# A change to a kernel

A Trainium2 kernel in raw Bass. Each change is traced through the code before it is run; then its result is given, and at the end why.

## The inputs

From the reference program:

~~~python
kernel_name = 'mk_gnn_ffn_d1_gnn_r8_29a998'
~~~

The reference program's inputs, by name, type and shape:

~~~text
x: float32 [6250, 512]
src: int32 [100000]
dst: int32 [100000]
edge_attr_20: float32 [100000, 20]
edge_attr_3: float32 [100000, 3]
edge_weight: float32 [100000]
L0_gnn_W_in2f_s: float32 [128, 128]
L0_gnn_W_in2f_v: float32 [128, 128]
L0_gnn_Wf1: float32 [20, 128]
L0_gnn_bf1: float32 [128]
L0_gnn_Wf2: float32 [128, 768]
L0_gnn_bf2: float32 [768]
L0_gnn_W1_s: float32 [256, 128]
L0_gnn_W1_v: float32 [256, 128]
L0_gnn_W2_s: float32 [128, 128]
L0_gnn_W2_v: float32 [128, 128]
L0_ffn_Wa: float32 [3, 160, 160]
L0_ffn_ba: float32 [3, 160]
L0_ffn_Ws: float32 [3, 160, 160]
L0_ffn_bs: float32 [3, 160]
~~~

## The kernel

This version passes the check below. Parts that the changes do not touch are left out, as marked.

~~~python
from contextlib import ExitStack
import numpy as np
import concourse.bass as bass
from concourse import mybir
F32 = mybir.dt.float32
BF16 = mybir.dt.bfloat16
F16 = mybir.dt.float16
I32 = mybir.dt.int32
ALU = mybir.AluOpType
ACT = mybir.ActivationFunctionType
AX = mybir.AxisListType
N = 6250
E = 100000
C = 128
D = 4 * C
NRBF = 20
P = 125
TPG = 4
GE = TPG * P
NG = E // GE
NT = N // P
WIN = 48
MAXP = (N + WIN - 1) // WIN
NP = N + WIN
# ... lines 25 to 32 left out
LOWS = 1 << LOW_BITS
HIGHS = ((N - 1) >> (BUCKET_BITS + LOW_BITS)) + 1
SRC, RCUT, UNIT, DST = C, C + 1, C + 2, C + 5
ROW = C + 6
class Steps:
    def __init__(self, sem, ahead=0):
        self.sem, self.ahead = sem, ahead
    def start(self, eng):
        if self.ahead:
            eng.sem_inc(self.sem, self.ahead)
    def wait(self, eng, step):
        eng.wait_ge(self.sem, step + 1 + self.ahead)
    def wait_apart(self, eng, step, passed):
        self.wait(eng, step)
        eng.sem_inc(passed, 1)
class Item:
    def __init__(self, g, it, slot, use, total):
        self.g, self.it, self.slot, self.use, self.total = g, it, slot, use, total
        self.first = isinstance(g, int) and g == 0
        self.fresh = isinstance(g, int) and g < 4
    def later(self, n):
        if isinstance(self.g, int) and self.g + n >= self.total:
# ... lines 55 to 60 stand in the diff
    for s in range(lead):
        body(item(k, 0, s, total))
    turns = (total - lead - reach) // 4
    with eng.Fori(0, turns) as i:
        for s in range(4):
            body(item(k, i, s + lead, total))
    for s in range(total - lead - 4 * turns):
        body(item(k, turns, s + lead, total))
def alloc(nc, ctx):
    def sb(name, shape, dt=F32):
        return ctx.enter_context(nc.sbuf_tensor(name, shape, dt))
    def ps(name, shape, dt=F32):
        return ctx.enter_context(nc.psum_tensor(name, shape, dt))
    def sem(name):
        return ctx.enter_context(nc.semaphore(name))
    return sb, ps, sem
def setup_and_nodes(nc, a, keep):
    with ExitStack() as ctx:
        sb, ps, sem = alloc(nc, ctx)
# ... lines 80 to 103 left out
        ident = keep["ident"]
# ... lines 105 to 108 left out
        s_w = sem("s_w")
# ... lines 110 to 134 left out
        def _(sp):
# ... lines 136 to 143 left out
            def load(tile):
                nxt = tile.later(4)
                if nxt:
                    normed.wait(sp, tile.it)
                    sp.dma_start(x_t[:, tile.slot, :], a["x"][bass.ds(nxt.g * P, P), :]).then_inc(s_x[tile.slot], 16)
            over(sp, 0, NT, 4, load)
        @block.gpsimd
        def _(pool):
            pool.memset(ident[:, :], 0.0).then_inc(s_id, 1)
# ... lines 153 to 155 left out
            pool.iota(keep["win_iota_int"][:, :], pattern=[[1, WIN]], base=0, channel_multiplier=0).then_inc(s_win, 1)
# ... lines 157 to 162 left out
            pool.iota(keep["row_iota_int"][:, :], pattern=[[1, C]], base=0, channel_multiplier=0).then_inc(s_win, 1)
            pool.iota(keep["part_iota_int"][:, :], pattern=[[0, 1]], base=0, channel_multiplier=1).then_inc(s_win, 1)
            pool.iota(keep["ends_iota_int"][:, :, :], pattern=[[GE - 1, 2], [GE, NG]], base=0, channel_multiplier=0).then_inc(s_win, 1)
# ... lines 166 to 180 left out
            pool.tensor_tensor(rsq[:, 0, :], rsq[:, 0, :], rsq[:, 1, :], ALU.add).then_inc(s_sq, 1)
            pool.wait_ge(s_sq, 2)
            pool.tensor_tensor(rsq[:, 0, :], rsq[:, 0, :], rsq[:, 2, :], ALU.add).then_inc(s_sq, 1)
            pool.wait_ge(s_ready, 32)
        @block.scalar
        def _(act):
            act.dma_start(wf2_raw[:, :], a["Wf2"][:, 0:D]).then_inc(s_w, 16)
            act.dma_start(bf2_raw[:, :], a["bf2"][:, 0:D].to_broadcast([P, D])).then_inc(s_w, 16)
            act.dma_start(w1_raw[:, 0:2, :], a["W1_s"].rearrange("(f h) c -> f h c", h=2)).then_inc(s_w, 16)
            act.dma_start(w1_raw[:, 2:4, :], a["W1_v"].rearrange("(f h) c -> f h c", h=2)).then_inc(s_w, 16)
            act.dma_start(w2_raw[:, 0, :], a["W2_s"]).then_inc(s_w, 16)
            act.dma_start(w2_raw[:, 1, :], a["W2_v"]).then_inc(s_w, 16)
            copied.start(act)
            for s in range(4):
                act.sem_inc(s_rows_out[s], 16)
            act.wait_ge(s_w_in, 32)
            nc.scalar.mul(w_in_s[:, :, :], w_in[:, :, :], RC).then_inc(s_setup, 1)
            act.wait_ge(s_w, 16 * 6)
# ... lines 199 to 204 left out
            def roots(tile):
                var.wait(act, tile.it)
                nc.scalar.activation(std[:, tile.slot:tile.slot + 1], mv[:, tile.slot, 1:2], ACT.Sqrt,
                                     bias=eps[:, 0:1]).then_inc(root.sem, 1)
            def body(tile):
# ... lines 210 to 214 left out
                act.dma_start(a["table"][bass.ds(tile.g * P, P), :], rows[:, tile.slot, :]).then_inc(s_rows_out[tile.slot], 16)
            def copy(tile):
                turned.wait(act, tile.it)
                projected.wait(act, tile.it - 4)
                nc.scalar.copy(xT[:, tile.slot, :, :], psT[tile.slot][:, :, :]).then_inc(copied.sem, 1)
# ... lines 220 to 228 left out
        def _(pe):
# ... lines 230 to 233 left out
            def turn(tile):
                normed.wait(pe, tile.it)
                copied.wait(pe, tile.it - 4)
                for b in range(4):
                    part = xn[:, tile.slot, 0:C] if b == 0 else xn[:, tile.slot, C + b - 1:C + b - 1 + 3 * C - 2:3]
                    last = nc.tensor.transpose(psT[tile.slot][:, b, :], part, ident[0:P, 0:P])
                last.then_inc(turned.sem, 1)
            def body(tile):
# ... lines 242 to 245 left out
                for b in range(4):
                    last = nc.tensor.matmul(psR[tile.slot][:, b, :], xT[:, tile.slot, b, :],
                                            w_in_s[:, min(b, 1), :], start=True, stop=True)
                last.then_inc(projected.sem, 1)
# ... lines 250 to 252 left out
        def _(dve):
            chain = [0]
            def link(ins):
                chain[0] += 1
                ins.then_inc(s_v, 1)
# ... lines 258 to 269 left out
            def moments(tile):
                dve.wait_ge(s_x[tile.slot], tile.use * 16 + 16)
# ... lines 272 to 282 left out
            def body(tile):
# ... lines 284 to 288 left out
                dve.wait_ge(s_rows_out[tile.slot], tile.use * 16 + 16)
# ... lines 290 to 306 left out
def count_edges(nc, a, keep):
    with ExitStack() as ctx:
        sb, ps, sem = alloc(nc, ctx)
# ... lines 310 to 348 left out
        def _(pe):
            counted.start(pe)
            def count(gr):
                hot_made.wait(pe, gr.it)
                stored.wait(pe, gr.it - 4)
                for t in range(TPG):
                    last = nc.tensor.matmul(ps_c[gr.slot][:, t * LOWS:(t + 1) * LOWS], high_hot[gr.slot][:, t, :],
                                            low4[gr.slot][:, t, :], start=True, stop=True)
                last.then_inc(counted.sem, 1)
# ... lines 358 to 364 left out
        def _(dve):
            chain = [0]
            def link(ins):
                chain[0] += 1
                ins.then_inc(s_v, 1)
# ... lines 370 to 394 left out
            nc.vector.tensor_reduce(row_total[:, :], total[:, :], AX.X, ALU.add).then_inc(s_row, 1)
# ... lines 396 to 400 left out
            for j in range(LOWS):
                ins = nc.vector.scalar_tensor_tensor(out=ended[:, :, :], in0=keep["ends_iota"][0:HIGHS, :, :], scalar=end[:, j:j + 1],
# ... lines 403 to 405 left out
            ins.then_inc(s_ended, 1)
# ... lines 407 to 414 left out
            nc.vector.tensor_scalar(keep["base"][:, :], ps_base[0:1, 0:NG], float(BUCKET), None, ALU.mult)
# ... lines 416 to 422 left out
def place_edges(nc, a, keep):
    with ExitStack() as ctx:
        sb, ps, sem = alloc(nc, ctx)
        fT = [sb(f"fT{s}", [NRBF + 1, GE]) for s in range(4)]
# ... lines 427 to 459 left out
        def _(sp):
            sp.wait_ge(s_ones, 1)
            def load(gr):
                spread_out.wait(sp, gr.it - 4)
                sp.dma_start(fT[gr.slot][0:NRBF, :], a["edge_attr_20"][:, bass.ds(gr.g * GE, GE)]).then_inc(s_f[gr.slot], 16)
# ... lines 465 to 476 left out
        def _(act):
            hidden_read.start(act)
            nc.scalar.preload_act_table_set("natural_log_exp_and_others")
            def body(gr):
# ... lines 481 to 484 left out
                if not gr.fresh:
                    act.wait_ge(s_out[gr.slot], gr.use * 64)
                nc.scalar.activation(rows[gr.slot][:, :, 0:C], ps_h[c][:, :, :], ACT.Relu).then_inc(hidden_read.sem, 1)
# ... lines 488 to 490 left out
                nc.scalar.activation(b[:, :, :], b[:, :, :], ACT.Ln, scale=0.5, bias=keep["half"][0:P, 0:1]).then_inc(log_made.sem, 1)
            over(act, 0, NG, 2, body, lead=4)
        @block.tensor
        def _(pe):
            spread_out.start(pe)
            looked.start(pe)
            def spread(gr):
                pe.wait_ge(s_f[gr.slot], gr.use * 16 + 16)
# ... lines 499 to 505 left out
                for i, out in enumerate((ps_key[gr.slot % 2], ps_high[gr.slot % 2])):
                    for t in range(TPG):
                        last = nc.tensor.matmul(out[:, t * P:(t + 1) * P], keys4[gr.slot][:, t, i:i + 1].to_broadcast([P, C]),
                                                keep["ident16"][0:P, 0:P], start=True, stop=True)
                last.then_inc(spread_out.sem, 1)
            def look_up(gr):
                high_made.wait(pe, gr.it)
                picked_made.wait(pe, gr.it - 1)
                for t in range(TPG):
                    last = nc.tensor.matmul(ps_look[:, t * LOWS:(t + 1) * LOWS], high_T[gr.slot % 2][:, t * P:(t + 1) * P],
                                            keep["places"][:, :, bass.ds(gr.g * TPG + t, 1)].rearrange("p l a -> p (l a)"),
                                            start=True, stop=True)
                last.then_inc(looked.sem, 1)
# ... lines 519 to 525 left out
        def _(dve):
            for st in (keys_made, high_made, ranked, picked_made, row_made):
                st.start(dve)
            for s in range(4):
                ins = nc.vector.memset(fT[s][:, :], 1.0)
            ins.then_inc(s_ones, 1)
            def keys(gr):
                spread_out.wait(dve, gr.it - 4)
                nc.vector.tensor_copy(keyf[gr.slot][:, :], keep["keys"][:, bass.ds(gr.g * TPG, TPG), 0]).then_inc(keyf_made.sem, 1)
                nc.vector.tensor_copy(keys4[gr.slot][:, :, :], keep["keys"][:, bass.ds(gr.g * TPG, TPG), :]).then_inc(keys_made.sem, 1)
            def from_psum(gr):
# ... lines 537 to 543 left out
                for t in range(TPG):
                    ins = nc.vector.scalar_tensor_tensor(out=same[c][:, t, :], in0=ps_key[c][0:P, t * P:(t + 1) * P],
                                                         scalar=keyf[gr.slot][:, t:t + 1], in1=keep["earlier"][0:P, 0:P],
                                                         op0=ALU.is_equal, op1=ALU.mult, accum_out=rank[c][:, t:t + 1])
                ins.then_inc(ranked.sem, 1)
            def to_row(gr):
                c = gr.slot % 2
                looked.wait(dve, gr.it)
                nc.vector.tensor_tensor(picked[c][:, :, :], ps_look[:, 0:TPG * LOWS].rearrange("p (t l) -> p t l", l=LOWS),
                                        keep["low_hot"][:, bass.ds(gr.g * TPG, TPG), :], ALU.mult).then_inc(picked_made.sem, 1)
                picked_made.wait(dve, gr.it)
                nc.vector.tensor_reduce(first_of[c][:, :], picked[c][:, :, :], AX.X, ALU.add).then_inc(first_made.sem, 1)
                log_made.wait(dve, gr.it)
                r = rows[gr.slot]
                nc.vector.tensor_tensor(r[:, :, 0:C], r[:, :, 0:C], size[c][:, :, :], ALU.add)
                nc.vector.tensor_copy(r[:, :, C:ROW], keep["edge"][:, bass.ds(gr.g * TPG, TPG), :])
                ranked.wait(dve, gr.it)
                first_made.wait(dve, gr.it)
                nc.vector.tensor_tensor(place[gr.slot][:, :], first_of[c][:, :], rank[c][:, :], ALU.add).then_inc(row_made.sem, 1)
            keys(item(0, 0, 0, NG))
            keys(item(0, 0, 1, NG))
            from_psum(item(0, 0, 0, NG))
# ... lines 566 to 572 left out
def sum_edges(nc, a, keep):
    with ExitStack() as ctx:
        sb, ps, sem = alloc(nc, ctx)
# ... lines 576 to 580 left out
        cut = [sb(f"cut{s}", [P, TPG, 4]) for s in range(2)]
        eq = sb("eq", [P, TPG, WIN])
        vu = sb("vu", [P, TPG, 3, C])
        dot2 = sb("dot2", [P, TPG, C])
        dot = [sb(f"dot{s}", [P, TPG, C]) for s in range(2)]
# ... lines 586 to 596 stand in the diff
        s_base = sem("s_base")
        s_zero = sem("s_zero")
        s_zero_v = sem("s_zero_v")
        h_turned = Steps(sem("h_turned"), 2)
        h_done = Steps(sem("h_done"), 2)
# ... lines 602 to 611 left out
        sum_made = Steps(sem("sum_made"), 16)
        sum_copied = Steps(sem("sum_copied"), 2)
        out_made = Steps(sem("out_made"), 2)
        added = Steps(sem("added"), 1)
        block = ctx.enter_context(nc.Block())
        def passes(eng):
            return eng.Fori(0, eng.value_load(keep["passes"][0:1, 0:1], min_val=1, max_val=MAXP))
        @block.sync
        def _(sp):
            by_group = a["sorted"].rearrange("(g p t) r -> p g (t r)", p=P, t=TPG)
            with passes(sp) as k:
                def load(gr):
                    sum_made.wait(sp, (gr.it - 4) * TPG + 3)
                    sp.dma_start(rows[gr.slot][:, :, :].rearrange("p t r -> p (t r)"),
                                 by_group[:, bass.ds(gr.g, 1), :].rearrange("p a r -> p (a r)")).then_inc(s_rows[gr.slot], 16)
                over(sp, k, NG, 3, load)
        @block.gpsimd
        def _(pool):
            nc.gpsimd.memset(keep["node_sums"][:, 2:4, :], 0.0).then_inc(s_zero, 1)
            pool.wait_ge(s_zero, 1)
            dot_made.start(pool)
            def wait(steps, step):
                steps.wait_apart(pool, step, s_gate)
            with passes(pool) as k:
                def gather(gr):
                    wait(msg_made, (gr.it - 4) * TPG + 3)
                    pool.wait_ge(s_rows[gr.slot], gr.use * 16 + 16)
                    pool.sem_inc(s_gate, 1)
                    pool.tensor_copy(dst4[gr.slot][:, :], rows[gr.slot][:, :, DST]).then_inc(dst_made.sem, 1)
                    wait(dst_made, gr.it)
                    for t in range(TPG):
                        pool.indirect_dma_start(got[gr.slot][:, t, :, :].rearrange("p b c -> p (b c)"), None, a["table"],
                                                bass.IndirectOffsetOnAxis(ap=dst4[gr.slot][:, t:t + 1], axis=0)
                                                ).then_inc(s_got[gr.slot], 16)
                def dots(gr):
                    wait(vu_made, gr.it)
                    wait(msg_made, (gr.it - 2) * TPG + 3)
                    pool.tensor_tensor(dot2[:, :, :], vu[:, :, 0, :], vu[:, :, 1, :], ALU.add).then_inc(dot_half.sem, 1)
                    wait(dot_half, gr.it)
                    pool.tensor_tensor(dot[gr.slot % 2][:, :, :], dot2[:, :, :], vu[:, :, 2, :], ALU.add).then_inc(dot_made.sem, 1)
                g0 = item(k, 0, 0, NG)
# ... lines 653 to 662 left out
        def _(act):
            vu_made.start(act)
            h_done.start(act)
            sum_copied.start(act)
            with passes(act) as k:
                def copy_hidden(gr):
                    h_turned.wait(act, gr.it)
                    w_made.wait(act, (gr.it - 2) * TPG + 3)
                    nc.scalar.copy(hT[gr.slot % 2][:, :], ps_h[:, 0:GE]).then_inc(h_done.sem, 1)
                def turn(gr):
                    act.wait_ge(s_got[gr.slot], gr.use * 64 + 64)
                    act.wait_ge(s_rows[gr.slot], gr.use * 16 + 16)
                    dot_made.wait(act, gr.it - 1)
                    for t in range(TPG):
                        for i in range(3):
# ... lines 678 to 687 stand in the diff
                def body(gr):
                    nxt = gr.later(1)
# ... lines 690 to 700 stand in the diff
            w_made.start(pe)
            sum_made.start(pe)
            out_made.start(pe)
            with passes(pe) as k:
                def hidden(gr):
                    pe.wait_ge(s_rows[gr.slot], gr.use * 16 + 16)
                    h_done.wait(pe, gr.it - 1)
                    for t in range(TPG):
                        last = nc.tensor.transpose(ps_h[:, t * P:(t + 1) * P], rows[gr.slot][:, t, 0:C], keep["ident"][0:P, 0:P])
                    last.then_inc(h_turned.sem, 1)
# ... lines 711 to 718 left out
                def add_up(slot, it, t):
                    msg_made.wait(pe, it * TPG + t)
                    if t == 0:
                        hot_made.wait(pe, it)
                        sum_copied.wait(pe, it - 2)
                    m, o, acc = msg[t], hot[slot % 2], ps_sum[slot % 2]
                    for b, cols, hots in ((0, slice(0, 1), slice(0, 1)), (1, slice(2, 5), slice(1, 4)),
                                          (2, slice(1, 2), slice(0, 1)), (3, slice(5, 6), slice(0, 1)),
                                          (4, slice(6, 7), slice(0, 1)), (5, slice(7, 8), slice(0, 1))):
                        last = nc.tensor.matmul(acc[:, cols, :].rearrange("p b w -> p (b w)"), m[:, b, :],
                                                o[:, t, hots, :].rearrange("p b w -> p (b w)"),
# ... lines 730 to 746 stand in the diff
                    for t in range(TPG):
                        weights(gr, t)
                        if t >= 2:
                            add_up(gr.slot, gr.it, t - 2)
                        elif not gr.first:
# ... lines 752 to 763 stand in the diff
                s.start(dve)
            nc.vector.memset(keep["node_sums"][:, 0:2, :], 0.0).then_inc(s_zero_v, 1)
            dve.wait_ge(s_zero_v, 1)
            dve.wait_ge(s_zero, 1)
            with passes(dve) as k:
                def numbers(gr):
                    dve.wait_ge(s_rows[gr.slot], gr.use * 16 + 16)
# ... lines 771 to 774 left out
                    nc.vector.tensor_tensor(col[c][:, :], r[:, :, SRC], keep["base_all"][:, bass.ds(gr.g, 1)].to_broadcast([P, TPG]),
                                            ALU.subtract).then_inc(num_made.sem, 1)
                def one_hots(gr):
                    num_made.wait(dve, gr.it)
                    nc.vector.tensor_tensor(eq[:, :, :], keep["win_iota"][:, :].unsqueeze(1).to_broadcast([P, TPG, WIN]),
                                            col[gr.slot % 2][:, :].unsqueeze(2).to_broadcast([P, TPG, WIN]),
                                            ALU.is_equal).then_inc(eq_made.sem, 1)
                def scale_hots(gr):
                    eq_made.wait(dve, gr.it)
                    sum_made.wait(dve, (gr.it - 2) * TPG + 3)
                    c = gr.slot % 2
                    nc.vector.tensor_tensor(hot[c][:, :, :, :], eq[:, :, :].unsqueeze(2).to_broadcast([P, TPG, 4, WIN]),
                                            cut[c][:, :, :].unsqueeze(3).to_broadcast([P, TPG, 4, WIN]),
                                            ALU.mult).then_inc(hot_made.sem, 1)
                def add_bias(gr, t):
                    w_made.wait(dve, gr.it * TPG + t)
                    msg_made.wait(dve, gr.it * TPG + t - 2)
                    nc.vector.tensor_tensor(wb[t % 2][:, :, :], ps_w[t][:, :, :], keep["bias"][:, :, :],
                                            ALU.add).then_inc(biased.sem, 1)
                def messages(gr, t):
                    if t == 0:
                        dve.wait_ge(s_got[gr.slot], gr.use * 64 + 64)
                        dot_made.wait(dve, gr.it)
                    biased.wait(dve, gr.it * TPG + t)
                    sum_made.wait(dve, (gr.it - 1) * TPG + t)
                    m, w, x = msg[t], wb[t % 2], got[gr.slot]
                    nc.vector.tensor_tensor(m[:, 0:2, :], w[:, 0:2, :], x[:, t, 0:1, :].to_broadcast([P, 2, C]), ALU.mult)
# ... lines 802 to 814 stand in the diff
                scale_hots(g0)
# ... lines 816 to 828 stand in the diff
                dve.wait_ge(s_base, k * 2 + 2)
NCH = 25
TPC = NT // NCH
NC_ = TPC * P
SOFT = 5 * NC_
# ... lines 834 to 840 left out
N_WEIGHTS = 36
NF = 5
def finish(nc, a, keep):
    with ExitStack() as ctx:
        sb, ps, sem = alloc(nc, ctx)
        x = sb("x", [P, 4, TPC, D])
        xl = sb("xl", [P, 4, TPC, D])
        st = [sb(f"st{s}", [C, 4, NC_]) for s in range(4)]
        soft = [sb(f"fsoft{s}", [C, SOFT]) for s in range(2)]
        stats = sb("fstats", [P, 4, TPC, 6])
        mv = sb("fmv", [P, 4, TPC, 2])
        std = sb("fstd", [P, 4, TPC])
        rstd = sb("frstd", [P, 4, TPC])
# ... lines 854 to 857 left out
        score = sb("score", [P, 2, TPC, 4, 16])
        best = sb("best", [P, 2, TPC, 4])
        any16 = sb("any16", [P, 2, TPC, 4])
        flags = sb("flags", [P, 2, TPC, 3])
        feats = sb("feats", [P, 2, TPC, 2, NF])
        mask = sb("mask", [P, 4, TPC, 4])
        fT = sb("ffT", [C, 2, 4 * P])
# ... lines 865 to 870 stand in the diff
        yr = sb("yr", [P, TPC, 2])
        yc = sb("yc", [P, TPC])
        hot = sb("fhot", [P, TPC, 2, 16])
        l1 = sb("l1", [C, 3, C])
        l2 = sb("l2", [C, 7, C])
        l3 = sb("l3", [C, 3, 4])
        b2 = sb("b2", [C, 3])
        ps_x = [ps(f"ps_x{t}", [P, 4, C]) for t in range(TPC)]
        ps_f = ps("ps_f", [C, 512])
        ps_l = [ps(f"ps_l{b}", [C, 512]) for b in range(4)]
        ps_y = ps("ps_y", [P, 512])
        y_ps = ps_y[:, 0:TPC * 2 * 4].rearrange("p (t q o) -> p t q o", q=2, o=4)
        s_zero = sem("f_zero")
        s_w = sem("f_w")
# ... lines 885 to 897 left out
        stat = Steps(sem("f_stat"))
        var = Steps(sem("f_var"))
        root = Steps(sem("f_root"))
        inv = Steps(sem("f_inv"))
        normed = Steps(sem("f_normed"))
# ... lines 903 to 910 stand in the diff
        done = Steps(sem("f_done"))
        dve_front = Steps(sem("dve_front"))
# ... lines 913 to 918 stand in the diff
        @block.sync
        def _(sp):
            for s in range(4):
                sp.dma_start(x[:, s, :, :], rows_of[s]).then_inc(s_x[s], 16)
            sp.wait_ge(s_zero, 1)
            wa, ws = a["Wa"], a["Ws"]
            weights = []
            for w, col in ((wa, (0, 0, C, 2, 0)), (ws, (1, 1, C, 2, HI))):
                first_block, _, _, rest_block, at = col
                for r, rows in ((0, slice(0, 2)), (2, slice(FLAG_IN, FLAG_IN + 2))):
                    weights.append((l1[r:r + 2, first_block, :], w[0, rows, 0:C]))
                    weights.append((l1[r:r + 2, rest_block, at:at + HI], w[0, rows, C:GE_DIM]))
            for m, bias in ((0, a["ba"]), (1, a["bs"])):
                weights.append((l1[4:5, m, :], bias[0:1, 0:C]))
                weights.append((l1[4:5, 2, m * HI:(m + 1) * HI], bias[0:1, C:GE_DIM]))
                weights.append((b2[:, m:m + 1], bias[1:2, 0:C].rearrange("a c -> c a")))
                weights.append((b2[m * HI:(m + 1) * HI, 2:3], bias[1:2, C:GE_DIM].rearrange("a c -> c a")))
                for o, q in ((0, RESULT), (2, CARRY_OUT)):
                    weights.append((b3[:, o + m:o + m + 1], bias[2:3, q:q + 1].to_broadcast([P, 1])))
            for m, w in ((0, wa), (1, ws)):
                weights.append((l2[:, 2 * m, :], w[1, 0:C, 0:C]))
                weights.append((l2[m * HI:(m + 1) * HI, 2 * m + 1, :], w[1, C:GE_DIM, 0:C]))
                weights.append((l2[:, 4 + m, m * HI:(m + 1) * HI], w[1, 0:C, C:GE_DIM]))
                weights.append((l2[m * HI:(m + 1) * HI, 6, m * HI:(m + 1) * HI], w[1, C:GE_DIM, C:GE_DIM]))
                for o, q in ((0, RESULT), (2, CARRY_OUT)):
                    weights.append((l3[:, m, o + m:o + m + 1], w[2, 0:C, q:q + 1]))
                    weights.append((l3[m * HI:(m + 1) * HI, 2, o + m:o + m + 1], w[2, C:GE_DIM, q:q + 1]))
            with nc.allow_non_contiguous_dma(reason="a few columns of the weights"):
                for dst, src in weights:
                    sp.dma_start(dst, src).then_inc(s_w, 16)
            assert len(weights) == N_WEIGHTS
            def move(ch):
                done.wait(sp, ch.it)
                sp.dma_start(out_rows[bass.ds(ch.g, 1)].rearrange("a p t d -> (a p) t d") if not isinstance(ch.g, int) else out_rows[ch.g],
                             x[:, ch.slot, :, :]).then_inc(s_out[ch.slot], 16)
                nxt = ch.later(4)
                if nxt:
                    sp.wait_ge(s_out[ch.slot], ch.use * 16 + 16)
                    sp.dma_start(x[:, ch.slot, :, :],
                                 rows_of[bass.ds(nxt.g, 1)].rearrange("a p t d -> (a p) t d") if not isinstance(nxt.g, int) else rows_of[nxt.g]
                                 ).then_inc(s_x[ch.slot], 16)
            over(sp, 0, NCH, 4, move)
            for s in range(4):
                sp.wait_ge(s_out[s], 16 * (NCH // 4 + (s < NCH % 4)))
        @block.gpsimd
        def _(pool):
            def wait(steps, step):
                steps.wait_apart(pool, step, s_gate)
            pool.iota(iota16_int[:, :], pattern=[[1, 16]], base=0, channel_multiplier=0).then_inc(s_iota, 1)
            def fetch(ch):
                wait(w2_done, ch.it - 4)
                pool.tensor_copy(st[ch.slot][:, :, :], keep["node_sums"][:, :, bass.ds(ch.g * NC_, NC_)]).then_inc(sums_here.sem, 1)
            def body(ch):
# ... lines 972 to 974 left out
                pool.tensor_tensor(x[:, ch.slot, :, :], x[:, ch.slot, :, :], xl[:, ch.slot, :, :], ALU.add).then_inc(added.sem, 1)
            pool.wait_ge(s_soft, 1)
            for s in range(3):
                fetch(item(0, 0, s, NCH))
            pool.wait_ge(s_soft, N // SOFT)
            over(pool, 0, NCH, 4, body)
# ... lines 981 to 987 stand in the diff
                if n >= 2:
                    act.wait_ge(s_soft, n - 1)
                nc.scalar.activation(b[:, :], keep["node_sums"][:, 0, n * SOFT:(n + 1) * SOFT], ACT.Abs).then_inc(s_abs, 1)
                act.wait_ge(s_abs, n + 1)
                nc.scalar.activation(b[:, :], b[:, :], ACT.Exp, scale=-1.0).then_inc(s_exp, 1)
                act.wait_ge(s_exp, n + 1)
                nc.scalar.activation(b[:, :], b[:, :], ACT.Ln, scale=0.5, bias=keep["half"][:, 0:1]).then_inc(s_ln, 1)
            def roots(ch):
                var.wait(act, ch.it)
# ... lines 997 to 1015 stand in the diff
            def body(ch):
# ... lines 1017 to 1027 stand in the diff
                s.start(pe)
            def through_w2(ch):
                sums_here.wait(pe, ch.it)
                x1_done.wait(pe, ch.it - 1)
                for t in range(TPC):
                    for b in range(4):
                        last = nc.tensor.matmul(ps_x[t][:, b, :], st[ch.slot][:, b, t * P:(t + 1) * P],
                                                keep["w2"][:, min(b, 1), :], start=True, stop=True)
                last.then_inc(w2_done.sem, 1)
            def turn(ch):
                feats_done.wait(pe, ch.it)
                f_copied.wait(pe, ch.it - 1)
                for q in range(2):
                    for t in range(TPC):
                        last = nc.tensor.transpose(ps_f[0:NF, (q * TPC + t) * P:(q * TPC + t + 1) * P],
                                                   feats[:, ch.slot % 2, t, q, :], keep["ident"][0:P, 0:P])
                last.then_inc(turned.sem, 1)
# ... lines 1045 to 1089 stand in the diff
                s.start(dve)
            for t in (l1, l2, l3):
                nc.vector.memset(t[:, :, :], 0.0)
            nc.vector.memset(b2[:, :], 0.0).then_inc(s_zero, 1)
            nc.vector.memset(feats[:, :, :, :, :], 1.0)
            nc.vector.memset(eps[:, :], EPS)
            nc.vector.memset(fT[:, :, :], 0.0).then_inc(s_zero, 1)
            dve.wait_ge(s_zero, 2)
            for n in range(N // SOFT):
                dve.wait_ge(s_ln, n + 1)
                v = keep["node_sums"][:, 0, n * SOFT:(n + 1) * SOFT]
                nc.vector.scalar_tensor_tensor(out=v, in0=v, scalar=0.0, in1=soft[n % 2][:, :], op0=ALU.max,
                                               op1=ALU.add).then_inc(s_soft, 1)
            dve.wait_ge(s_iota, 1)
            nc.vector.tensor_copy(iota16[:, :], iota16_int[:, :]).then_inc(s_v, 1)
            dve.wait_ge(s_v, 1)
# ... lines 1106 to 1112 stand in the diff
                dve.wait_ge(s_x[c], ch.use * 16 + 16)
                w2_done.wait(dve, ch.it)
                for t in range(TPC):
                    nc.vector.tensor_tensor(x[:, c, t, 0:C], x[:, c, t, 0:C], ps_x[t][:, 0, :], ALU.add)
                    v = x[:, c, t, C:D].rearrange("p (d i) -> p d i", i=3)
                    last = nc.vector.tensor_tensor(v, v, ps_x[t][:, 1:4, :].rearrange("p i d -> p d i"), ALU.add)
                last.then_inc(x1_done.sem, 1)
                x1_done.wait(dve, ch.it)
                for t in range(TPC):
                    last = nc.vector.bn_stats(stats[:, c, t, :], x[:, c, t, :])
                last.then_inc(stat.sem, 1)
                stat.wait_apart(dve, ch.it, s_gate_v)
                for t in range(TPC):
                    last = nc.vector.bn_aggr(mv[:, c, t, :], stats[:, c, t, :])
                last.then_inc(var.sem, 1)
            def decode(ch):
# ... lines 1129 to 1132 left out
                for t in range(TPC):
                    last = nc.vector.tensor_scalar(xl[:, c, t, :], x[:, c, t, :], mv[:, c, t, 0:1], rstd[:, c, t:t + 1],
                                                   ALU.subtract, ALU.mult)
                last.then_inc(normed.sem, 1)
                normed.wait(dve, ch.it)
                nc.vector.scalar_tensor_tensor(out=score[:, h].rearrange("p t n j -> p t (n j)"), in0=xl[:, c, :, NIB:NIB + 64],
                                               scalar=0.5, in1=weight16[:, :, :].rearrange("p n j -> p (n j)").unsqueeze(1).to_broadcast([P, TPC, 64]),
# ... lines 1140 to 1142 left out
                nc.vector.tensor_copy(feats[:, h, :, :, 2:4], xl[:, c, :, FLAG:FLAG + 2].unsqueeze(2).to_broadcast([P, TPC, 2, 2])
# ... lines 1144 to 1157 left out
            def outputs(it, c):
                def step(n, ins):
                    ins.then_inc(dve_tail.sem, 1)
                    dve_tail.wait(dve, it * TAIL + n)
                l3_done.wait(dve, it)
                nc.vector.tensor_tensor(y[:, :, :, :], y_ps, b3[:, :].unsqueeze(1).unsqueeze(1).to_broadcast([P, TPC, 2, 4]),
                                        ALU.add).then_inc(y_read.sem, 1)
                y_read.wait(dve, it)
                for t in range(TPC):
                    ins = nc.vector.tensor_tensor(yy[:, t].rearrange("p q (o m) -> p q o m", m=2), y[:, t].rearrange("p q (o m) -> p q o m", m=2),
                                                  mask[:, c, t, 0:2].unsqueeze(1).unsqueeze(1).to_broadcast([P, 2, 2, 2]), ALU.mult)
                step(0, ins)
                step(1, nc.vector.tensor_tensor(ym[:, :, :, :], yy[:, :, :, 0:4:2], yy[:, :, :, 1:4:2], ALU.add))
# ... lines 1171 to 1173 left out
                nc.vector.tensor_scalar(yr[:, :, :], yr[:, :, :], float(2 ** 23), None, ALU.add).then_inc(dve_tail.sem, 1)
# ... lines 1175 to 1177 left out
                nc.vector.tensor_tensor(hot[:, :, :, :], iota16[:, :].unsqueeze(1).unsqueeze(1).to_broadcast([P, TPC, 2, 16]),
                                        yr[:, :, :].unsqueeze(3).to_broadcast([P, TPC, 2, 16]), ALU.is_equal).then_inc(hot_made.sem, 1)
                hot_made.wait(dve, it)
                for t in range(TPC):
                    ins = nc.vector.tensor_scalar(hot[:, t, :, :], hot[:, t, :, :], mask[:, c, t, 2:3], 2.0, ALU.mult, ALU.mult)
                ins.then_inc(hot_scaled.sem, 1)
                hot_scaled.wait(dve, it)
                added.wait(dve, it)
                o = x[:, c, :, OUTPUT:OUTPUT + 32]
                nc.vector.tensor_tensor(o, o, hot[:, :, :, :].rearrange("p t q j -> p t (q j)"), ALU.add)
                o = x[:, c, :, OUTPUT + 32]
                nc.vector.tensor_tensor(o, o, yc[:, :], ALU.add).then_inc(done.sem, 1)
            hot_made = Steps(s_hot)
            hot_scaled = Steps(s_hot_scaled)
            c0, c1 = (item(0, 0, s, NCH) for s in range(2))
            add_rows(c0)
            add_rows(c1)
            decode(c0)
            def body(ch):
                if ch.later(1):
                    decode(ch.later(1))
                if ch.later(2):
# ... lines 1200 to 1205 stand in the diff
    with ExitStack() as ctx:
        sb, ps, sem = alloc(nc, ctx)
        keep = {
            "ident": sb("ident", [C, C]),
            "w2": sb("w2", [C, 2, C]),
            "half": sb("half", [C, 1]),
        }
        keep.update({
            "base": sb("base", [1, NG], I32),
            "base_all": sb("base_all", [P, NG]),
            "passes": sb("passes", [1, 1], I32),
            "win_iota_int": sb("win_iota_int", [P, WIN], I32),
            "win_iota": sb("win_iota", [P, WIN]),
            "wf2": sb("wf2", [C, 4, C]),
            "bias": sb("bias", [P, 4, C]),
            "w1": sb("w1", [C, 4, C]),
        })
        with ExitStack() as place_ctx:
            sb, ps, sem = alloc(nc, place_ctx)
# ... lines 1225 to 1243 left out
        sb, ps, sem = alloc(nc, ctx)
        keep["node_sums"] = ctx.enter_context(nc.sbuf_tensor("node_sums", [C, 4, NP], F32))
# ... lines 1246 to 1280 left out
~~~

## The check

Each version is built for the chip and then run in the instruction-level simulator with its race detector on. The run must end, and the outputs must be finite and agree with the reference within bounds. A version can fail by a data race, a semaphore race, a deadlock, NaN or inf, wrong values, a read of memory that it has not written, or a refusal by the build. The simulator fills memory that was never written with NaN and refuses most reads of bytes that still belong to an earlier tile.

## Change 1, to the kernel above

~~~diff
--- before.py
+++ after.py
@@ -55,6 +55,8 @@
             return None
         s = self.slot + n
         return Item(self.g + n, self.it + n, s % 4, self.use + s // 4, self.total)
+    def pair(self, n=0):
+        return self.use * 2 + (self.slot + n) // 2
 def item(k, i, s, total):
     return Item(i * 4 + s, k * total + i * 4 + s, s % 4, k * (total // 4) + i + s // 4, total)
 def over(eng, k, total, reach, body, lead=1):
@@ -586,11 +588,11 @@
         hot = [sb(f"hot{s}", [P, TPG, 4, WIN]) for s in range(2)]
         wb = [sb(f"wb{s}", [P, 4, C]) for s in range(2)]
         msg = [sb(f"msg{s}", [P, 6, C]) for s in range(TPG)]
-        sums = [sb(f"sums{s}", [C, 8, WIN]) for s in range(2)]
+        sums = [sb(f"sums{s}", [C, 8, 2, WIN]) for s in range(2)]
         ps_h = ps("ps_h", [C, 512])
         ps_w = [ps(f"ps_w{t}", [P, 4, C]) for t in range(TPG)]
         ps_sum = [ps(f"ps_sum{s}", [C, 8, WIN]) for s in range(2)]
-        ps_out = ps("ps_out", [C, 8, WIN])
+        ps_out = ps("ps_out", [C, 4, 2, WIN])
         s_rows = [sem(f"s_rows{s}") for s in range(4)]
         s_got = [sem(f"s_got{s}") for s in range(4)]
         s_gate = sem("s_gate")
@@ -678,10 +680,11 @@
                             last = nc.scalar.activation(vu[:, t, i, :], got[gr.slot][:, t, 1 + i, :], ACT.Copy,
                                                         scale=rows[gr.slot][:, t, UNIT + i:UNIT + i + 1])
                     last.then_inc(vu_made.sem, 1)
-                def copy_sums(gr, it):
-                    sum_made.wait(act, it * TPG + 3)
-                    out_made.wait(act, it - 2)
-                    nc.scalar.copy(sums[gr][:, :, :], ps_sum[gr][:, :, :]).then_inc(sum_copied.sem, 1)
+                def copy_sums(after):
+                    sum_made.wait(act, (after.it - 1) * TPG + 3)
+                    out_made.wait(act, after.pair(-1) - 2)
+                    of = (after.slot - 1) % 4
+                    nc.scalar.copy(sums[of // 2][:, :, of % 2, :], ps_sum[of % 2][:, :, :]).then_inc(sum_copied.sem, 1)
                 g0 = item(k, 0, 0, NG)
                 turn(g0)
                 copy_hidden(g0)
@@ -690,11 +693,11 @@
                     if nxt:
                         copy_hidden(nxt)
                     if not gr.first:
-                        copy_sums((gr.slot + 1) % 2, gr.it - 1)
+                        copy_sums(gr)
                     if nxt:
                         turn(nxt)
                 over(act, k, NG, 2, body)
-                copy_sums(1, k * NG + NG - 1)
+                copy_sums(item(k, NG // 4, 0, NG))
         @block.tensor
         def _(pe):
             h_turned.start(pe)
@@ -730,17 +733,17 @@
                                                 start=(t == 0 and b == 0), stop=(t == TPG - 1 and b == 5),
                                                 skip_group_check=True)
                     last.then_inc(sum_made.sem, 1)
-                def through_w1(slot, it):
-                    sum_copied.wait(pe, it)
-                    added.wait(pe, it - 1)
-                    s = sums[slot % 2]
+                def through_w1(after):
+                    sum_copied.wait(pe, after.it - 1)
+                    added.wait(pe, after.it - 3)
+                    s = sums[(after.slot - 1) % 4 // 2]
                     w1 = keep["w1"]
-                    nc.tensor.matmul(ps_out[:, 0, :], w1[:, 0, :], s[:, 0, :], start=True, stop=False, skip_group_check=True)
-                    nc.tensor.matmul(ps_out[:, 0, :], w1[:, 1, :], s[:, 1, :], start=False, stop=False, skip_group_check=True)
-                    v = ps_out[:, 1:4, :].rearrange("p b w -> p (b w)")
-                    nc.tensor.matmul(v, w1[:, 2, :], s[:, 2:5, :].rearrange("p b w -> p (b w)"), start=False, stop=False,
-                                     skip_group_check=True)
-                    nc.tensor.matmul(v, w1[:, 3, :], s[:, 5:8, :].rearrange("p b w -> p (b w)"), start=False, stop=True,
+                    def flat(t):
+                        return t.rearrange("p b g w -> p (b g w)")
+                    nc.tensor.matmul(flat(ps_out[:, 0:1]), w1[:, 0, :], flat(s[:, 0:1]), start=True, stop=False, skip_group_check=True)
+                    nc.tensor.matmul(flat(ps_out[:, 0:1]), w1[:, 1, :], flat(s[:, 1:2]), start=False, stop=False, skip_group_check=True)
+                    nc.tensor.matmul(flat(ps_out[:, 1:4]), w1[:, 2, :], flat(s[:, 2:5]), start=False, stop=False, skip_group_check=True)
+                    nc.tensor.matmul(flat(ps_out[:, 1:4]), w1[:, 3, :], flat(s[:, 5:8]), start=False, stop=True,
                                      skip_group_check=True).then_inc(out_made.sem, 1)
                 hidden(item(k, 0, 0, NG))
                 def body(gr):
@@ -752,12 +755,12 @@
                             add_up(gr.slot + 1, gr.it - 1, t + 2)
                         if t == 0 and gr.later(1):
                             hidden(gr.later(1))
-                        if t == 2 and not gr.first:
-                            through_w1(gr.slot + 1, gr.it - 1)
+                        if t == 2 and gr.slot % 2 == 0 and not gr.first:
+                            through_w1(gr)
                 over(pe, k, NG, 2, body)
                 for t in (2, 3):
                     add_up(1, k * NG + NG - 1, t)
-                through_w1(1, k * NG + NG - 1)
+                through_w1(item(k, NG // 4, 0, NG))
         @block.vector
         def _(dve):
             for s in (biased, num_made, hot_made, msg_made, added):
@@ -802,13 +805,16 @@
                     nc.vector.tensor_tensor(m[:, 2, :], w[:, 2, :], dot[gr.slot % 2][:, t, :], ALU.mult)
                     nc.vector.tensor_tensor(m[:, 3:6, :], w[:, 3:4, :].to_broadcast([P, 3, C]), x[:, t, 1:4, :],
                                             ALU.mult).then_inc(msg_made.sem, 1)
-                def add_window(g, it):
-                    start = dve.value_load(keep["base"][0:1, bass.ds(g, 1)] if not isinstance(g, int) else keep["base"][0:1, g:g + 1],
-                                           min_val=0, max_val=N)
-                    out_made.wait(dve, it)
-                    added.wait(dve, it - 1)
-                    part = keep["node_sums"][:, :, bass.ds(start, WIN)]
-                    nc.vector.tensor_tensor(part, ps_out[:, 0:4, :], part, ALU.add).then_inc(added.sem, 1)
+                def add_windows(after):
+                    for n in range(2):
+                        g = after.g - 2 + n
+                        at = keep["base"][0:1, g:g + 1] if isinstance(g, int) else keep["base"][0:1, bass.ds(g, 1)]
+                        start = dve.value_load(at, min_val=0, max_val=N)
+                        if n == 0:
+                            out_made.wait(dve, after.pair() - 1)
+                        added.wait(dve, after.it - 3 + n)
+                        part = keep["node_sums"][:, :, bass.ds(start, WIN)]
+                        nc.vector.tensor_tensor(part, ps_out[:, :, n, :], part, ALU.add).then_inc(added.sem, 1)
                 g0 = item(k, 0, 0, NG)
                 numbers(g0)
                 one_hots(g0)
@@ -816,13 +822,13 @@
                 def body(gr):
                     for t in range(TPG):
                         add_bias(gr, t)
-                        if t == TPG - 1 and not gr.first:
-                            add_window(gr.g - 1, gr.it - 1)
+                        if t == TPG - 1 and gr.slot % 2 == 0 and not gr.first:
+                            add_windows(gr)
                         if t < 3 and gr.later(1):
                             (numbers, one_hots, scale_hots)[t](gr.later(1))
                         messages(gr, t)
                 over(dve, k, NG, 2, body)
-                add_window(NG - 1, k * NG + NG - 1)
+                add_windows(item(k, NG // 4, 0, NG))
                 e, b = keep["base_all"], keep["base"]
                 nc.vector.tensor_scalar(e[:, :], e[:, :], float(WIN), None, ALU.add).then_inc(s_base, 1)
                 nc.vector.tensor_scalar(b[:, :], b[:, :], float(WIN), float(N), ALU.add, ALU.min).then_inc(s_base, 1)
@@ -865,6 +871,7 @@
         h1 = sb("h1", [C, 3, 4 * P])
         h2 = sb("h2", [C, 2, 3, 4 * P])
         b3 = sb("b3", [P, 4])
+        yT = sb("yT", [4, 2, 4 * P])
         y = sb("y", [P, TPC, 2, 4])
         yy = sb("yy", [P, TPC, 2, 4])
         ym = sb("ym", [P, TPC, 2, 2])
@@ -903,8 +910,8 @@
         feats_done = Steps(sem("feats_done"))
         turned = Steps(sem("f_turned"), 2)
         f_copied = Steps(sem("f_copied"), 1)
-        layer_made = Steps(sem("layer_made"), 12)
-        relu_made = Steps(sem("relu_made"), 4)
+        layer_made = Steps(sem("layer_made"), 14)
+        layer_read = Steps(sem("layer_read"), 7)
         l3_done = Steps(sem("l3_done"), 2)
         y_read = Steps(sem("y_read"), 1)
         added = Steps(sem("f_added"))
@@ -913,6 +920,9 @@
         dve_tail = Steps(sem("dve_tail"))
         s_hot = sem("f_hot")
         s_hot_scaled = sem("f_hot_scaled")
+        OUTS = 7
+        def bank(ch, n):
+            return ps_l[(ch.slot * OUTS + n) % 4]
         block = ctx.enter_context(nc.Block())
         rows_of = a["x"].rearrange("(n t p) d -> n p t d", t=TPC, p=P)
         out_rows = a["out"].rearrange("(n t p) d -> n p t d", t=TPC, p=P)
@@ -981,7 +991,7 @@
         @block.scalar
         def _(act):
             f_copied.start(act)
-            relu_made.start(act)
+            layer_read.start(act)
             nc.scalar.preload_act_table_set("natural_log_exp_and_others")
             for n in range(N // SOFT):
                 b = soft[n % 2]
@@ -997,19 +1007,23 @@
                 nc.scalar.activation(std[:, ch.slot, :], mv[:, ch.slot, :, 1], ACT.Sqrt, bias=eps[:, 0:1]).then_inc(root.sem, 1)
             def copy_feats(ch):
                 turned.wait(act, ch.it)
-                layer_made.wait(act, (ch.it - 2) * 6 + 2)
+                layer_made.wait(act, (ch.it - 2) * OUTS + 2)
                 nc.scalar.copy(fT[0:NF, ch.slot % 2, :], ps_f[0:NF, 0:4 * P]).then_inc(f_copied.sem, 1)
             def relus1(ch):
-                layer_made.wait(act, (ch.it - 1) * 6 + 5)
+                layer_made.wait(act, (ch.it - 1) * OUTS + 6)
                 for b in range(3):
-                    layer_made.wait(act, ch.it * 6 + b)
-                    nc.scalar.activation(h1[:, b, :], ps_l[(ch.slot * 6 + b) % 4][:, 0:4 * P], ACT.Relu).then_inc(relu_made.sem, 1)
+                    layer_made.wait(act, ch.it * OUTS + b)
+                    nc.scalar.activation(h1[:, b, :], bank(ch, b)[:, 0:4 * P], ACT.Relu).then_inc(layer_read.sem, 1)
+            def copy_y(ch):
+                l3_done.wait(act, ch.it - 3)
+                layer_made.wait(act, ch.it * OUTS + 3)
+                nc.scalar.copy(yT[:, (ch.slot - 1) % 2, :], bank(ch, 3)[0:4, 0:4 * P]).then_inc(layer_read.sem, 1)
             def relus2(ch):
-                l3_done.wait(act, ch.it - 2)
+                layer_made.wait(act, (ch.it - 1) * OUTS + 3)
                 for b in range(3):
-                    layer_made.wait(act, ch.it * 6 + 3 + b)
-                    nc.scalar.activation(h2[:, ch.slot % 2, b, :], ps_l[(ch.slot * 6 + 3 + b) % 4][:, 0:4 * P], ACT.Relu,
-                                         bias=b2[:, b:b + 1]).then_inc(relu_made.sem, 1)
+                    layer_made.wait(act, ch.it * OUTS + 4 + b)
+                    nc.scalar.activation(h2[:, ch.slot % 2, b, :], bank(ch, 4 + b)[:, 0:4 * P], ACT.Relu,
+                                         bias=b2[:, b:b + 1]).then_inc(layer_read.sem, 1)
             for s in range(2):
                 roots(item(0, 0, s, NCH))
             copy_feats(item(0, 0, 0, NCH))
@@ -1017,11 +1031,17 @@
                 relus1(ch)
                 if ch.later(1):
                     copy_feats(ch.later(1))
+                if ch.first:
+                    layer_read.wait(act, 2)
+                    act.sem_inc(layer_read.sem, 1)
+                else:
+                    copy_y(ch)
                 if ch.later(2):
                     roots(ch.later(2))
                 relus2(ch)
             act.wait_ge(s_w, 16 * N_WEIGHTS)
             over(act, 0, NCH, 4, body)
+            copy_y(item(0, NCH // 4, NCH % 4, NCH))
         @block.tensor
         def _(pe):
             for s in (w2_done, turned, layer_made, l3_done):
@@ -1045,45 +1065,55 @@
             def layer1(ch):
                 f_copied.wait(pe, ch.it)
                 for b in range(3):
-                    relu_made.wait(pe, ch.it * 6 + b - 4)
-                    nc.tensor.matmul(ps_l[(ch.slot * 6 + b) % 4][:, 0:4 * P], l1[:, b, :], fT[:, ch.slot % 2, :],
+                    layer_read.wait(pe, ch.it * OUTS + b - 4)
+                    nc.tensor.matmul(bank(ch, b)[:, 0:4 * P], l1[:, b, :], fT[:, ch.slot % 2, :],
                                      start=True, stop=True).then_inc(layer_made.sem, 1)
-            def layer2(ch):
-                relu_made.wait(pe, ch.it * 6 + 2)
-                for b, ins in enumerate((((0, 0), (2, 1)), ((1, 2), (2, 3)), ((0, 4), (1, 5), (2, 6)))):
-                    for n, (i, w) in enumerate(ins):
-                        last = nc.tensor.matmul(ps_l[(ch.slot * 6 + 3 + b) % 4][:, 0:4 * P], l2[:, w, :], h1[:, i, :],
-                                                start=(n == 0), stop=(n == len(ins) - 1))
-                    last.then_inc(layer_made.sem, 1)
+            def layer2(ch, b):
+                layer_read.wait(pe, ch.it * OUTS + 2)
+                ins = (((0, 0), (2, 1)), ((1, 2), (2, 3)), ((0, 4), (1, 5), (2, 6)))[b]
+                for n, (i, w) in enumerate(ins):
+                    last = nc.tensor.matmul(bank(ch, 4 + b)[:, 0:4 * P], l2[:, w, :], h1[:, i, :],
+                                            start=(n == 0), stop=(n == len(ins) - 1))
+                last.then_inc(layer_made.sem, 1)
             def layer3(ch):
-                relu_made.wait(pe, ch.it * 6 + 5)
-                y_read.wait(pe, ch.it - 1)
+                layer_read.wait(pe, ch.it * OUTS - 1)
+                for b in range(3):
+                    last = nc.tensor.matmul(bank(ch, 3)[0:4, 0:4 * P], l3[:, b, :], h2[:, (ch.slot - 1) % 2, b, :],
+                                            start=(b == 0), stop=(b == 2))
+                last.then_inc(layer_made.sem, 1)
+            def turn_back(ch):
+                layer_read.wait(pe, ch.it * OUTS + 3)
+                y_read.wait(pe, ch.it - 2)
                 for q in range(2):
                     for t in range(TPC):
-                        for b in range(3):
-                            at = (q * TPC + t) * P
-                            last = nc.tensor.matmul(y_ps[:, t, q, :], h2[:, ch.slot % 2, b, at:at + P], l3[:, b, :],
-                                                    start=(b == 0), stop=(b == 2))
+                        at = (q * TPC + t) * P
+                        last = nc.tensor.matmul(y_ps[:, t, q, :], yT[:, (ch.slot - 1) % 2, at:at + P], keep["ident"][0:4, 0:4],
+                                                start=True, stop=True)
                 last.then_inc(l3_done.sem, 1)
-            def before(ch):
-                s = (ch.slot - 1) % 4
-                return Item(None, ch.it - 1, s, None, NCH)
             def body(ch):
                 layer1(ch)
                 if ch.later(2):
                     through_w2(ch.later(2))
                 if ch.later(1):
                     turn(ch.later(1))
+                if ch.first:
+                    layer_made.wait(pe, 2)
+                    pe.sem_inc(layer_made.sem, 1)
+                else:
+                    layer3(ch)
+                layer2(ch, 0)
                 if not ch.first:
-                    layer3(before(ch))
-                layer2(ch)
-            pe.wait_ge(s_w, 16 * N_WEIGHTS)
-            pe.wait_ge(s_zero, 2)
+                    turn_back(ch)
+                layer2(ch, 1)
+                layer2(ch, 2)
             through_w2(item(0, 0, 0, NCH))
             through_w2(item(0, 0, 1, NCH))
+            pe.wait_ge(s_zero, 2)
             turn(item(0, 0, 0, NCH))
+            pe.wait_ge(s_w, 16 * N_WEIGHTS)
             over(pe, 0, NCH, 4, body)
-            layer3(item(0, NCH // 4, 0, NCH))
+            layer3(item(0, NCH // 4, NCH % 4, NCH))
+            turn_back(item(0, NCH // 4, NCH % 4, NCH))
         @block.vector
         def _(dve):
             for s in (x1_done, y_read):
@@ -1106,7 +1136,6 @@
             nc.vector.tensor_scalar(weight16[:, :, :], iota16[:, :].unsqueeze(1).to_broadcast([P, 4, 16]), -1.0, 16.0,
                                     ALU.mult, ALU.add).then_inc(s_v, 1)
             dve.wait_ge(s_v, 2)
-            dve.wait_ge(s_w, 16 * N_WEIGHTS)
             FRONT, TAIL = 4, 5
             def add_rows(ch):
                 c = ch.slot
@@ -1200,6 +1229,7 @@
                     add_rows(ch.later(2))
                 if not ch.first:
                     outputs(ch.it - 1, (ch.slot - 1) % 4)
+            dve.wait_ge(s_w, 16 * N_WEIGHTS)
             over(dve, 0, NCH, 4, body)
             outputs(NCH - 1, (NCH - 1) % 4)
 def build(nc, a):
~~~

### Trace

1. The diff, hunk by hunk.
- `pair(n)` is added to `Item`.
- `sums` becomes [C,8,2,WIN], and `ps_out` becomes [C,4,2,WIN].
- `copy_sums(after)` indexes `sums`, `ps_sum`, `out_made` and `sum_copied`; its tail call changes.
- `through_w1(after)` does two groups at once, on even slots, and waits on `added`.
- `add_windows(after)` does two DVE adds into `node_sums`.
- `yT` [4,2,500] is new.
- `layer_made` now starts at 14. `layer_read` replaces `relu_made` and starts at 7. `OUTS = 7` and `bank` are new.
- ACT gets `copy_y`, a first-chunk increment and a tail call.
- PE gets `layer2(ch, b)`, a new `layer3`, `turn_back`, a first-chunk increment, moved waits and a new tail.
- DVE waits on `s_w` later.

2. Pair numbering. NG = 200, so `over(..., 2, body)` runs g=0, then 49 turns over slots 1,2,3,0, then g=197..199. `pair(-1)` gives slot 1: 2·use, slot 2: 2·use, slot 3: 2·use+1, slot 0: 2·use−1. That is the pair of the preceding group. The tail item has it = 200k+200 and slot 0, so `pair()-1` = 100k+99, the last pair of the pass.

3. `sums` reuse. `of` = 0,1,2,3 selects `sums[0]` halves 0 and 1, then `sums[1]` halves 0 and 1. Could a copy overwrite a half that PE still reads? `out_made.wait(act, after.pair(-1) - 2)` needs p+1 with two given ahead: pair 0 needs 1, pair 2 needs 3, which is the completion of pair 0. This closes, and `ps_sum[of % 2]` keeps group parity.

4. `ps_out`. It holds 4·2·48 fp32 = 1536 bytes, the same bytes as 8·48, so it fits one bank. The first product covers columns 0..95 with `start=True`; the third covers 96..383 with `start=False`. The Trainium skill's PSUM page says a `first_mm` matmul clears the written bits of the whole bank on the quadrants it writes, so the third overwrites and the fourth adds. The values are sound.

5. `ps_out` between PE and DVE. `added.wait(pe, after.it - 3)` at after=2 needs 1 (the start); at after=4 it needs 3, meaning windows 0 and 1 are read. DVE waits `out_made` 3 for pair 0. Between its two adds, `added.wait(dve, after.it - 3 + n)` needs 1 and then 2, so overlapping windows in `node_sums` are ordered. At the tail it needs 200k+199, which is 1 plus 200k plus 198 windows. All are reachable.

6. Could that block cycle? At t=2 of an even group PE needs `sum_copied` for the previous group. ACT gives that after `copy_hidden(nxt)`, whose `h_turned` came at t=0, and after `sum_made` of the previous group's t=3, which PE issued at t=1. DVE's `out_made` wait at t=3 follows `messages(gr,0)`, which `add_up(gr,0)` needed. No cycle appears. The growth of `sums` is 3 KiB.

7. Layer indices in `finish`. Each chunk gives PE increments 0,1,2 (`layer1`), 3 (`layer3`, or `pe.sem_inc` for the first chunk), and 4,5,6 (`layer2`). Slot·7 mod 4 equals it·7 mod 4, so `bank` rotates in step.
- `layer1` index n waits for read n−4.
- `layer3` waits it·7−1, which is both index 3 minus 4 and the last `relus2` of the previous chunk, so `h2` is written.
- `layer2` waits it·7+2, which covers the bank readers it·7..it·7+2 and `h1`.

8. First chunk. PE waits `layer_made` 2+1+14 = 17 and raises it to 18. ACT waits `layer_read` 10 and raises it to 11. Each is incremented by its own engine after its earlier increments have landed, so the later waits keep their meaning.

9. `yT` and the new operands. `copy_y` for it=1 writes slot 0 after `l3_done` ≥ 1, which the start gives; for it=3 it waits for the first `turn_back`. `layer3` takes [C,4] weights against [C,500], giving a [4,500] output. `turn_back` multiplies yT [4,125] by a 4×4 identity, giving [125,4] in `y_ps`. `y_read.wait(pe, ch.it - 2)` guards the earlier reader. The shapes are legal.

10. Middle chunk, it=10. PE's 70 earlier increments take `layer_made` to 84; `layer1` takes it to 87 and `layer3` to 88. `copy_y` waits 10·7+3+1+14 = 88. It meets exactly, because `layer1` of the same chunk contributed three.

11. The tail. Does the same formula hold for `copy_y(item(0, NCH // 4, NCH % 4, NCH))`? The item is i=6, s=1: g=25, it=25, slot 1. After chunks 0..24, `layer_made` is 14 + 25·7 = 189. PE then runs `layer3(item(...))`, whose wait on `layer_read` 174+1+7 = 182 is met (7 + 175 = 182). It adds one, so `layer_made` is 190. No `layer1` runs for a chunk 25.

12. ACT's tail `copy_y` waits `layer_made.wait(act, ch.it * OUTS + 3)`: 175+3+1+14 = 193. The semaphore stops at 190. PE's next instruction, `turn_back`, waits `layer_read` 25·7+3+1+7 = 186, while the count stands at 182 and could reach only 183 even after `copy_y`. PE has no further increment before that wait: its printed tail is `over`, `layer3`, `turn_back`. ACT's is `over`, `copy_y`. The three missing counts belong to the absent `layer1`.

13. Consequences. `l3_done` for chunk 24 never arrives, so DVE's `outputs(NCH - 1, ...)` sticks at `l3_done.wait`. `done` stays short, and SP never sends the last chunk.

14. Moved waits. DVE's `s_w` wait now precedes `over`, and `b3` is first read in `outputs`, inside it. PE still waits `s_zero` and `s_w` before `layer1` reads `l1` and `fT`. ACT keeps its `s_w` wait ahead of `b2`. These close.

15. Weighing. The pairing of groups and the steady-state rotation hold on every count traced. The last-chunk drain asks for 193 and 186 where 190 and 182 are reached, on every schedule. Nothing earlier in the printed lines shows a race. The forecast is that the run stalls at the end of `finish`, with ACT and PE waiting on counts that never come.

Verdict before the run: it deadlocks (chance of passing: 3 in 100).

### Result

The version deadlocked.

~~~text
DeadlockException: Deadlock detected!
simulate(): machine quiescent with 17 timeline(s) still parked — deadlock:
  core 0 I-4597: parked on SemWait { wait: SyncWait { sync_type: semaphore, id: 226, ant_name: Some("f_done"), wait_mode: sem_ge_imm, wait_value: Some(25), wait_reg: None }, receive_overhead_ns: 0 }
  core 0 I-5038: parked on SemWait { wait: SyncWait { sync_type: semaphore, id: 221, ant_name: Some("layer_made"), wait_mode: sem_ge_imm, wait_value: Some(193), wait_reg: None }, receive_overhead_ns: 8 }
  core 0 I-5510: parked on SemWait { wait: SyncWait { sync_type: semaphore, id: 222, ant_name: Some("layer_read"), wait_mode: sem_ge_imm, wait_value: Some(186), wait_reg: None }, receive_overhead_ns: 12 }
  core 0 I-6163: parked on SemWait { wait: SyncWait { sync_type: semaphore, id: 223, ant_name: Some("l3_done"), wait_mode: sem_ge_imm, wait_value: Some(27), wait_reg: None }, receive_overhead_ns: 7 }
[cut]
~~~

## Trying a fix

Steps 11 and 12 found it: ACT's tail `copy_y` is parked on `layer_made` 193 against 190, PE's `turn_back` on `layer_read` 186 against 182. `l3_done` 27 and `f_done` 25 follow. Each drain must supply three counts itself, after its earlier increments land.

~~~diff
--- before.py
+++ after.py
@@ -1042,4 +1042,6 @@
             act.wait_ge(s_w, 16 * N_WEIGHTS)
             over(act, 0, NCH, 4, body)
+            layer_read.wait(act, NCH * OUTS - 1)
+            act.sem_inc(layer_read.sem, 3)
             copy_y(item(0, NCH // 4, NCH % 4, NCH))
         @block.tensor
@@ -1113,4 +1115,6 @@
             pe.wait_ge(s_w, 16 * N_WEIGHTS)
             over(pe, 0, NCH, 4, body)
+            layer_made.wait(pe, NCH * OUTS - 1)
+            pe.sem_inc(layer_made.sem, 3)
             layer3(item(0, NCH // 4, NCH % 4, NCH))
             turn_back(item(0, NCH // 4, NCH % 4, NCH))
~~~

PE waits for 189, raises `layer_made` to 192, and `layer3` makes 193. ACT waits for 182, raises `layer_read` to 185, and `copy_y` makes 186. `turn_back` then brings `l3_done` to 27. Both raises follow every increment counted by earlier waits, so no such wait can pass early. The risk left is a wrong value or race in the last chunk that the deadlock hid; the bank and `yT` indices agree on recount. Chance of passing: 90 in 100.

The patched version passed the check.

The run confirms that both drains end, the outputs agree and no race is reported; the patched version was not run on a chip. The patch cures the fault and gives up nothing of the change: its two waits ask for counts that `layer3` and `copy_y` already depend on. "Each drain must supply three counts itself" is too strong, since tail waits three lower would also be reachable. The changes in `sum_edges` were never tested alone.

## Why change 1 failed

The code's rule decides the case: `wait` needs `step + 1 + self.ahead`, so a drain call may name only a step whose total the increments really made can reach. Before the change, `layer3(item(0, NCH // 4, 0, NCH))` took the last chunk's own item, `it` 24, and waited for that chunk's ReLUs and for the previous chunk's `y_read`, all of which are really made. A chip would hang on the same waits (not run); the Trainium skill's page on debugging hangs names an unsatisfiable set of semaphore waits as a usual cause.

The trace in hindsight. Steps 11 and 12 decided it: they took the drain item's `it` as 25 and compared each awaited total with the increments that are really issued. Step 13's consequence is confirmed by the message as well. Since the failing run got to the end of `finish`, the cycle asked about in step 6 did not occur in it, and the first-chunk counts of step 8 and the middle count of step 10 were met. The patched version passed with the paired windows of steps 2 to 5 and the moved waits of step 14 unchanged.

To carry over. When a stage is delayed into the next iteration and its waits use that iteration's step numbers, recount the drain call after the loop: increments that the missing iteration would have made must be supplied there or left out of the awaited total.
